# A change to a kernel

A Trainium2 kernel in Tile for eight cores. Each change is traced through the code before it is run; then its result is given, and at the end why.

## The inputs

From the reference program:

~~~python
kernel_name = 'mk_adj_preln_d1_adj_r2_330335'
_drawn_inputs = setup_float32
def setup_float32(seed: int=0):
    np.random.seed(seed)
    _w = jnp.asarray
    def _rec_inputs():
        import jax
        import jax.numpy as jnp
        _gk = jax.random.key(0)
        x = -0.003407 + 1.001 * jax.random.normal(jax.random.fold_in(_gk, 1), (64, 128, 128), jnp.float32)
        _a = jax.random.bernoulli(jax.random.fold_in(_gk, 2), 0.015625, (64, 128, 128))
        _a = jnp.logical_or(_a, jnp.swapaxes(_a, -1, -2))
        _a = jnp.logical_or(_a, jnp.eye(128, dtype=bool))
        _af = _a.astype(jnp.float32)
        _af = _af * jax.random.uniform(jax.random.fold_in(_gk, 3), (64, 128, 128), jnp.float32, 0.05, 1)
        adj = _af
        return (x, adj)
    x, adj = _rec_inputs()
    def _L0_gnn_setup():
        import jax, jax.numpy as jnp
        import numpy as np
        B, S, H, HID = (1, 512, 128, 128)
        LN_EPS = 1e-05
        def _layernorm(y, gamma, beta):
            mu = jnp.mean(y, axis=-1, keepdims=True)
            var = jnp.mean(jnp.square(y - mu), axis=-1, keepdims=True)
            return (y - mu) * jax.lax.rsqrt(var + LN_EPS) * gamma + beta
        key = jax.random.key(0)
        ks = jax.random.split(key, 8)
        x = jax.random.normal(ks[0], (B, S, H), dtype=jnp.float32)
        adj = jax.random.uniform(ks[1], (B, S, S), dtype=jnp.float32)
        W1 = jax.random.normal(ks[2], (2 * H, HID), dtype=jnp.float32) / np.sqrt(2 * H)
        b1 = jnp.zeros((HID,), dtype=jnp.float32)
        W2 = jax.random.normal(ks[3], (HID, HID), dtype=jnp.float32) / np.sqrt(HID)
        b2 = jnp.zeros((HID,), dtype=jnp.float32)
        gamma = jnp.ones((HID,), dtype=jnp.float32)
        beta = jnp.zeros((HID,), dtype=jnp.float32)
        return {'x': x, 'adj': adj, 'W1': W1, 'b1': b1, 'W2': W2, 'b2': b2, 'gamma': gamma, 'beta': beta}
    _L0_gnn_all = _L0_gnn_setup()
    _L0_gnn_in = {k: v for k, v in _L0_gnn_all.items() if k in ('W1', 'b1', 'W2', 'b2', 'gamma', 'beta')}
    del _L0_gnn_all
    return {'x': x, 'adj': adj, 'L0_gnn_W1': _L0_gnn_in['W1'], 'L0_gnn_b1': _L0_gnn_in['b1'], 'L0_gnn_W2': _L0_gnn_in['W2'], 'L0_gnn_b2': _L0_gnn_in['b2'], 'L0_gnn_gamma': _L0_gnn_in['gamma'], 'L0_gnn_beta': _L0_gnn_in['beta']}
def setup_float32(seed=0):
    import zlib
    import numpy as np
    out = dict(_drawn_inputs(seed))
    spreads = {'L0_gnn_b1': (0.0, 0.1),
     'L0_gnn_b2': (0.0, 0.1),
     'L0_gnn_gamma': (1.0, 0.2),
     'L0_gnn_beta': (0.0, 0.1)}
    factors = {}
    for name, (base, spread) in spreads.items():
        noise = np.random.default_rng([zlib.crc32(name.encode()), seed]).standard_normal(out[name].shape)
        drawn = base * np.exp(spread * noise) if base else spread * noise
        out[name] = jnp.asarray(drawn.astype(out[name].dtype))
    for name, factor in factors.items():
        out[name] = (out[name] * factor).astype(out[name].dtype)
    return out
def setup_inputs():
    return {k: jnp.asarray(v).astype(jnp.bfloat16) for k, v in setup_float32(0).items()}
~~~

## The kernel

This version passes the check below.

~~~python
from contextlib import ExitStack
from concourse import mybir
from concourse.bass import MemoryType
from concourse.libnrt import PhysicalAddress
from concourse.replica_groups import get_dma_mask_from_physical, logical_to_physical_core_id
BF = mybir.dt.bfloat16
F32 = mybir.dt.float32
I32 = mybir.dt.int32
U16 = mybir.dt.uint16
ALU = mybir.AluOpType
ACT = mybir.ActivationFunctionType
AX = mybir.AxisListType
LN_EPS = 1e-5
def input_shard_spec():
    c = ("core_a", "core_b", "hbm")
    return {"x": (c, None, None), "adj": (c, None, None)}
def kernel(tc, ins, outs):
    nc = tc.nc
    x, adj = ins["x"], ins["adj"]
    W1, b1, W2, b2 = ins["L0_gnn_W1"], ins["L0_gnn_b1"], ins["L0_gnn_W2"], ins["L0_gnn_b2"]
    gamma, beta = ins["L0_gnn_gamma"], ins["L0_gnn_beta"]
    out = outs[0]
    NB, T = 8, 6
    V = 16 - T
    NP = 2
    GROUPS = [(0, 2), (2, 5), (5, 8)]
    SEND = [(0, 2), (2, 4), (4, 6), (6, 7), (7, 8)]
    with ExitStack() as es:
        const = es.enter_context(tc.sbuf_pool(name="const", bufs=1))
        work = es.enter_context(tc.sbuf_pool(name="work", bufs=2))
        deep = es.enter_context(tc.sbuf_pool(name="deep", bufs=3))
        keep = es.enter_context(tc.sbuf_pool(name="keep", bufs=8))
        dram = es.enter_context(tc.tile_pool(name="dram", bufs=1, space=MemoryType.DRAM))
        psb = es.enter_context(tc.psum_pool(name="psb", bufs=2))
        ps1 = es.enter_context(tc.psum_pool(name="ps1", bufs=1))
        def ctile(name, shape, dt):
            return const.tile(shape, dt, name=name)
        x_sb = ctile("x_sb", [128, NB, 128], BF)
        a_sb = ctile("a_sb", [128, NB, 128], BF)
        w1_sb = ctile("w1_sb", [128, 2, 128], BF)
        w2_sb = ctile("w2_sb", [128, 128], BF)
        rows = ctile("rows", [128, 3, 128], BF)
        cols = ctile("cols", [128, 2], BF)
        lo, hi = GROUPS[0]
        nc.sync.dma_start(out=x_sb[:, lo:hi, :], in_=x[lo:hi].rearrange("b i h -> i b h"))
        nc.scalar.dma_start(out=a_sb[:, lo:hi, :], in_=adj[lo:hi].rearrange("b i j -> i b j"))
        nc.sync.dma_start(out=w1_sb[:], in_=W1[:, :].rearrange("(c h) k -> h c k", c=2))
        nc.sync.dma_start(out=w2_sb[:], in_=W2[:, :])
        for lo, hi in GROUPS[1:]:
            nc.sync.dma_start(out=x_sb[:, lo:hi, :], in_=x[lo:hi].rearrange("b i h -> i b h"))
            nc.sync.dma_start(out=a_sb[:, lo:hi, :], in_=adj[lo:hi].rearrange("b i j -> i b j"))
            if lo == GROUPS[1][0]:
                nc.sync.dma_start(out=rows[:, 0, :], in_=b2[:].partition_broadcast(128))
                nc.sync.dma_start(out=cols[:, 0:1], in_=b1[:].unsqueeze(1))
                nc.sync.dma_start(out=cols[:, 1:2], in_=b2[:].unsqueeze(1))
        for n, v in enumerate((gamma, beta)):
            nc.sync.dma_start(out=rows[:, 1 + n, :], in_=v[:].partition_broadcast(128))
        ident = ctile("ident", [128, 128], BF)
        nc.gpsimd.memset(ident[:], 0.0)
        nc.gpsimd.affine_select(out=ident[:], in_=ident[:], compare_op=ALU.not_equal, fill=1.0,
                                base=0, pattern=[[-1, 128]], channel_multiplier=1)
        def iota(t, pattern, base, cm):
            nc.gpsimd.iota(t[:], pattern=pattern, base=base, channel_multiplier=cm,
                           allow_small_or_imprecise_dtypes=True)
        jrow = ctile("jrow", [128, 128], F32)
        iota(jrow, [[-1, 128]], 127, 0)
        jcol = ctile("jcol", [128, 1], F32)
        iota(jcol, [[0, 1]], 127, -1)
        ecol = ctile("ecol", [128, 1], F32)
        iota(ecol, [[0, 1]], 0, 1)
        vrow = ctile("vrow", [128, V], F32)
        iota(vrow, [[1, V]], 0, 0)
        tri = ctile("tri", [128, 128], BF)
        nc.gpsimd.memset(tri[:], 1.0)
        nc.gpsimd.affine_select(out=tri[:], in_=tri[:], compare_op=ALU.is_ge, fill=0.0,
                                base=0, pattern=[[1, 128]], channel_multiplier=-1)
        fld = ctile("fld", [128, NB, 2, 17], BF)
        nc.gpsimd.memset(fld[:], 0.0)
        H = ctile("H", [128, NB, 129], BF)
        nc.gpsimd.memset(H[:, :, 0:1], 1.0)
        eps = ctile("eps", [128, 1], F32)
        nc.vector.memset(eps[:], LN_EPS)
        ones = ctile("ones", [128, 1], BF)
        nc.vector.memset(ones[:], 1.0 / 128)
        hT = ctile("hT", [128, NB, 128], BF)
        hh = ctile("hh", [128, NB, 2, 128], BF)
        key = ctile("key", [128, NB, 128], F32)
        key2 = ctile("key2", [128, NB, 128], F32)
        mx = ctile("mx", [128, NB, 16], F32)
        ki = ctile("ki", [128, NB, 16], I32)
        ji = ctile("ji", [128, NB, 16], I32)
        sa = ctile("sa", [128, NB], F32)
        xp = ctile("xp", [128, NB, 128], F32)
        def jr(b, t):
            return fld[:, b, 0, t:t + 1]
        def fields(sl, ss):
            nc.vector.tensor_copy(ki[:, sl, ss], mx[:, sl, ss])
            nc.vector.tensor_scalar(ji[:, sl, ss], ki[:, sl, ss], 127, None, op0=ALU.bitwise_and)
            nc.vector.tensor_copy(fld[:, sl, 0, ss], ji[:, sl, ss])
            nc.vector.tensor_scalar(ji[:, sl, ss], ki[:, sl, ss], 7, None, op0=ALU.logical_shift_right)
            nc.vector.tensor_copy(fld[:, sl, 1, ss].bitcast(U16), ji[:, sl, ss])
        def norm(g):
            lo, hi = GROUPS[g]
            n_b = hi - lo
            st = work.tile([128, 3, 6], F32, name="st")
            mv = work.tile([128, 3, 2], F32, name="mv")
            rs = work.tile([128, 2, 3], F32, name="rs")
            for n in range(n_b):
                nc.vector.bn_stats(st[:, n, :], x_sb[:, lo + n, :])
                nc.vector.bn_aggr(mv[:, n, :], st[:, n, :])
            nc.scalar.activation(rs[:, 0, 0:n_b], mv[:, 0:n_b, 1], ACT.Sqrt, bias=eps[:])
            nc.vector.reciprocal(rs[:, 0, 0:n_b], rs[:, 0, 0:n_b])
            nc.vector.scalar_tensor_tensor(rs[:, 1, 0:n_b], mv[:, 0:n_b, 0], -1.0, rs[:, 0, 0:n_b],
                                           op0=ALU.mult, op1=ALU.mult)
            xn = work.tile([128, 3, 128], BF, name="xn")
            pT = ps1.tile([128, 3, 128], BF, name="pT", tag="W")
            for n in range(n_b):
                if g == 0:
                    nc.scalar.activation(xn[:, n, :], x_sb[:, lo + n, :], ACT.Identity,
                                         scale=rs[:, 0, n:n + 1], bias=rs[:, 1, n:n + 1])
                else:
                    nc.gpsimd.tensor_scalar(xn[:, n, :], x_sb[:, lo + n, :], rs[:, 0, n:n + 1],
                                            rs[:, 1, n:n + 1], op0=ALU.mult, op1=ALU.add)
                nc.tensor.transpose(pT[:, n, :], xn[:, n, :], ident[:])
            nc.scalar.activation(hT[:, lo:hi, :], pT[:, 0:n_b, :], ACT.Relu)
            pH = psb.tile([128, 4, 2, 128], F32, name="pH", tag="P")
            for n in range(n_b):
                nc.tensor.matmul(pH[:, n], lhsT=hT[:, lo + n, :], rhs=w1_sb[:], start=True, stop=True)
            nc.scalar.activation(hh[:, lo:hi, 1, :], pH[:, 0:n_b, 1, :], ACT.Copy)
            nc.scalar.activation(hh[:, lo:hi, 0, :], pH[:, 0:n_b, 0, :], ACT.Copy)
        def top(g):
            lo, hi = GROUPS[g]
            nc.vector.scalar_tensor_tensor(key[:, lo:hi, :], a_sb[:, lo:hi, :].bitcast(U16), 128.0,
                                           jrow[:].unsqueeze(1).to_broadcast([128, hi - lo, 128]),
                                           op0=ALU.mult, op1=ALU.add)
            for b in range(lo, hi):
                nc.vector.max(mx[:, b, 0:8], key[:, b, :])
            fields(slice(lo, hi), slice(0, 8))
        jB = {}
        def indices(lo, hi):
            n = (hi - lo) * T
            pJ = ps1.tile([128, 128], BF, name="pJ", tag="W")
            jf = work.tile([128, 3 * T], BF, name="jf")
            nc.vector.tensor_copy(jf[:, 0:n].rearrange("p (b t) -> p b t", t=T), fld[:, lo:hi, 0, 0:T])
            nc.tensor.transpose(pJ[0:n, :], jf[:, 0:n], ident[:])
            jT = work.tile([3 * T, 128], BF, name="jT")
            nc.scalar.activation(jT[0:n, :], pJ[0:n, :], ACT.Copy)
            jd = dram.tile([3 * T, 128], BF, name=f"jd{lo}")
            nc.sync.dma_start(out=jd[0:n, :], in_=jT[0:n, :])
            for b in range(lo, hi):
                jB[b] = keep.tile([128, T, 128], BF, name="jB")
                nc.sync.dma_start(out=jB[b][:].rearrange("p t i -> p (t i)"),
                                  in_=jd[(b - lo) * T:(b - lo + 1) * T, :]
                                  .rearrange("t i -> (t i)").partition_broadcast(128))
        w2c = ctile("w2c", [128, 128], BF)
        w2g = ctile("w2g", [128, 129], BF)
        nc.gpsimd.memset(w2g[:, 128:129], 0.0)
        b2g = ctile("b2g", [128, 128], F32)
        b1c = ctile("b1c", [128, 1], F32)
        b2c = ctile("b2c", [128, 1], F32)
        m2 = ctile("m2", [128, 2], F32)
        def weights():
            nc.vector.reduce_sum(m2[:, 0:1], w2_sb[:], axis=AX.X)
            nc.vector.reduce_sum(m2[:, 1:2], rows[:, 0, :], axis=AX.X)
            nc.vector.tensor_scalar(m2[:], m2[:], 1.0 / 128, None, op0=ALU.mult)
            nc.vector.tensor_scalar(w2c[:], w2_sb[:], m2[:, 0:1], None, op0=ALU.subtract)
            nc.gpsimd.tensor_copy(b1c[:], cols[:, 0:1])
            nc.gpsimd.tensor_scalar(b2c[:], cols[:, 1:2], m2[:, 1:2], None, op0=ALU.subtract)
            nc.gpsimd.tensor_tensor(w2g[:, 0:128], w2c[:], rows[:, 1, :], op=ALU.mult)
            nc.gpsimd.tensor_scalar(b2g[:], rows[:, 0, :], m2[:, 1:2], None, op0=ALU.subtract)
            nc.gpsimd.tensor_tensor(b2g[:], b2g[:], rows[:, 1, :], op=ALU.mult)
        def cuts(n):
            return [(lo, min(lo + 4, n)) for lo in range(0, n, 4)]
        def front(n, jcols, pre, jb=None):
            P = deep.tile([128, 8, 128], BF, name="P")
            if jb is None:
                pA = ps1.tile([128, 8, 128], BF, name="pA", tag="W")
                for t in range(n):
                    nc.tensor.transpose(pA[:, t, :], jcols(t).to_broadcast([128, 128]), ident[:])
                jb = pA
            nc.vector.tensor_scalar(P[:, 0:n, :], jb[:, 0:n, :], jcol[:], None, op0=ALU.is_equal)
            h = deep.tile([128, 8, 128], BF, name="h")
            sq = deep.tile([128, 8, 128], BF, name="sq")
            pP = psb.tile([128, 8, 128], F32, name="pP", tag="P")
            for lo, hi in cuts(n):
                pre(pP, P, lo, hi)
            nc.scalar.activation(h[:, 0:n, :], pP[:, 0:n, :], ACT.Relu, bias=b1c[:])
            pY = ps1.tile([128, 8, 128], F32, name="pY", tag="Y")
            for lo, hi in cuts(n):
                nc.tensor.matmul(pY[:, lo:hi, :], lhsT=w2c[:], rhs=h[:, lo:hi, :], start=True, stop=True)
            nc.scalar.activation(sq[:, 0:n, :], pY[:, 0:n, :], ACT.Square, bias=b2c[:])
            return pP, h, sq
        def back(n, pV, h, sq, aw, sw):
            for t in range(n):
                nc.tensor.matmul(pV[:, t:t + 1], lhsT=sq[:, t, :], rhs=ones[:], start=True, stop=True)
            sd = work.tile([128, 8], F32, name="sd")
            nc.scalar.activation(sd[:, 0:n], pV[:, 0:n], ACT.Sqrt, bias=eps[:])
            nc.vector.reciprocal(sd[:, 0:n], sd[:, 0:n])
            w = work.tile([128, 8], BF, name="w")
            nc.vector.scalar_tensor_tensor(w[:, 0:n], aw, 1.0, sd[:, 0:n], op0=ALU.mult, op1=ALU.mult,
                                           accum_out=sw)
            pW = ps1.tile([128, 8, 128], BF, name="pW", tag="W")
            for t in range(n):
                nc.tensor.transpose(pW[:, t, :], w[:, t:t + 1].to_broadcast([128, 128]), ident[:])
            wh = deep.tile([128, 8, 128], BF, name="wh")
            nc.vector.tensor_tensor(wh[:, 0:n, :], pW[:, 0:n, :], h[:, 0:n, :], op=ALU.mult)
            return w, wh
        state = {}
        def S1(b):
            def pre(pP, P, lo, hi):
                nc.tensor.matmul(pP[:, lo:hi, :], lhsT=w1_sb[:, 0, :],
                                 rhs=hT[:, b, :].unsqueeze(1).to_broadcast([128, hi - lo, 128]),
                                 start=True, stop=False)
                nc.tensor.matmul(pP[:, lo:hi, :], lhsT=hh[:, b, 1, :], rhs=P[:, lo:hi, :],
                                 start=False, stop=True)
            state[b] = front(T, lambda t: jr(b, t), pre, jB.get(b))
        def S2(b):
            pP, h, sq = state[b]
            sw = keep.tile([128, 1], F32, name="sw")
            w, wh = back(T, pP[:, 7, :], h, sq, fld[:, b, 1, 0:T], sw[:])
            whs = keep.tile([128, 3, 128], BF, name="whs")
            nc.gpsimd.tensor_tensor(whs[:], wh[:, 0:3, :], wh[:, 3:6, :], op=ALU.add)
            state[b] = whs, sw
        E = ctile("E", [128, NB, 128], BF)
        ET = ctile("ET", [128, NB, 128], BF)
        Y2 = ctile("Y2", [128, NB, 130], BF)
        sel = ctile("sel", [128, 4, NB, V], F32)
        F = ctile("F", [128, NB, 2, V + 1], F32)
        rk = ctile("rk", [128, NB], F32)
        av = ctile("av", [128, NB], F32)
        jv = ctile("jv", [128, NB], BF)
        c2 = ctile("c2", [128, NB], BF)
        def second():
            for b in range(NB):
                nc.vector.match_replace(key2[:, b, :], mx[:, b, 0:8], key[:, b, :], 0.0)
                nc.vector.max(mx[:, b, 8:16], key2[:, b, :])
            nc.vector.tensor_scalar(sel[:, 0], mx[:, :, T:16], 128.0, None, op0=ALU.is_ge)
            with nc.allow_low_precision("integers below 17"):
                nc.vector.reduce_sum(c2[:], sel[:, 0], axis=AX.X)
            fields(slice(0, NB), slice(8, 16))
        def lists():
            pE = psb.tile([128, NB, 128], F32, name="pE", tag="P")
            for b in range(NB):
                nc.tensor.matmul(pE[:, b, :], lhsT=c2[:, b:b + 1].to_broadcast([128, 128]), rhs=tri[:],
                                 start=True, stop=True)
            pO2 = ps1.tile([128, NB], F32, name="pO2", tag="O")
            nc.tensor.matmul(pO2[:], lhsT=tri[:], rhs=c2[:], start=True, stop=True)
            nc.vector.tensor_scalar(H[:, :, 1:129], pE[:], ecol[:], None, op0=ALU.is_le)
            nc.vector.tensor_tensor(ET[:], H[:, :, 0:128], H[:, :, 1:129], op=ALU.subtract)
            nc.vector.tensor_tensor(fld[:, :, 0, 16], pO2[:], c2[:], op=ALU.subtract)
            pE2 = ps1.tile([128, NB, 128], BF, name="pE2", tag="W")
            for b in range(NB):
                nc.tensor.transpose(pE2[:, b, :], ET[:, b, :], ident[:])
            nc.scalar.activation(E[:], pE2[:], ACT.Copy)
            pF = ps1.tile([128, NB, 2, V + 1], F32, name="pF", tag="O")
            for b in range(NB):
                nc.tensor.matmul(pF[:, b], lhsT=E[:, b, :], rhs=fld[:, b, :, T:17], start=True, stop=True)
            nc.scalar.activation(F[:], pF[:], ACT.Copy)
            nc.vector.tensor_scalar(rk[:], F[:, :, 0, V], -1.0, ecol[:], op0=ALU.mult, op1=ALU.add)
            nc.vector.tensor_tensor(sel[:, 1], vrow[:].unsqueeze(1).to_broadcast([128, NB, V]),
                                    rk[:].unsqueeze(2).to_broadcast([128, NB, V]), op=ALU.is_equal)
            nc.vector.tensor_tensor(sel[:, 2], sel[:, 1], F[:, :, 0, 0:V], op=ALU.mult)
            nc.vector.tensor_tensor(sel[:, 3], sel[:, 1], F[:, :, 1, 0:V], op=ALU.mult)
            with nc.allow_low_precision("integers below 128"):
                nc.vector.reduce_sum(jv[:], sel[:, 2], axis=AX.X)
            nc.vector.reduce_sum(av[:], sel[:, 3], axis=AX.X)
        def residual():
            nc.vector.reduce_sum(sa[:], fld[:, :, 1, 0:16], axis=AX.X)
            for b in range(NB):
                nc.gpsimd.tensor_scalar(xp[:, b, :], rows[:, 2, :], sa[:, b:b + 1], None, op0=ALU.mult)
                nc.gpsimd.tensor_tensor(xp[:, b, :], xp[:, b, :], x_sb[:, b, :], op=ALU.add)
        def edges():
            def pre(pP, P, lo, hi):
                for t in range(lo, hi):
                    nc.tensor.matmul(pP[:, t, :], lhsT=hh[:, t, 0, :], rhs=E[:, t, :],
                                     start=True, stop=False)
                    nc.tensor.matmul(pP[:, t, :], lhsT=hh[:, t, 1, :], rhs=P[:, t, :],
                                     start=False, stop=True)
            _, h, sq = front(NB, lambda t: jv[:, t:t + 1], pre)
            pV = ps1.tile([128, 8], F32, name="pV", tag="O")
            junk = work.tile([128, 1], F32, name="junk")
            w, wh = back(NB, pV, h, sq, av[:], junk[:])
            nc.vector.tensor_copy(Y2[:, :, 128], w[:])
            pY2 = ps1.tile([128, 8, 128], F32, name="pY2", tag="Y")
            for t in range(NB):
                nc.tensor.matmul(pY2[:, t, :], lhsT=wh[:, t, :], rhs=w2g[:, 0:128], start=True, stop=True)
            nc.scalar.activation(Y2[:, :, 0:128], pY2[:], ACT.Copy)
        mine = ctile("mine", [128, NB, 128], BF)
        every = ctile("every", [128, 8, NB, 128], BF)
        def final(b):
            whs, sw = state[b]
            pO = ps1.tile([128, 129], F32, name="pO", tag="O")
            nc.tensor.matmul(pO[:], lhsT=ET[:, b, :], rhs=Y2[:, b, 0:129], start=True, stop=False)
            for t in range(3):
                nc.tensor.matmul(pO[:], lhsT=whs[:, t, :], rhs=w2g[:], start=False, stop=(t == 2))
            t0 = work.tile([128, 128], F32, name="t0")
            s1 = work.tile([128, 1], F32, name="s1")
            nc.vector.tensor_tensor(s1[:], sw[:], pO[:, 128:129], op=ALU.add)
            nc.vector.scalar_tensor_tensor(t0[:], b2g[:], s1[:], pO[:, 0:128], op0=ALU.mult, op1=ALU.add)
            nc.gpsimd.tensor_tensor(mine[:, b, :], t0[:], xp[:, b, :], op=ALU.add)
        out_v = out[:, :, :].rearrange("(r b) i l -> i r b l", r=8)
        norm(0)
        top(0)
        weights()
        S1(0)
        norm(1)
        top(1)
        indices(*GROUPS[1])
        S1(1)
        S2(0)
        norm(2)
        top(2)
        indices(*GROUPS[2])
        S1(2)
        S2(1)
        second()
        S1(3)
        S2(2)
        lists()
        residual()
        S1(4)
        S2(3)
        nc.gpsimd.memset(every[:].bitcast(I32), 0)
        edges()
        with tc.collective(replica_groups=[list(range(8))], shared_outs=[every[:]], sems=len(SEND)) as cc:
            def send(n, last):
                for arm in tc.SwitchCoreId([mybir.EngineType.Pool]):
                    rank = arm.logical % 8
                    if rank:
                        if n is not None:
                            lo, hi = SEND[n]
                            dst = logical_to_physical_core_id(arm.logical - rank, arm.node_id_4, trn_type="TRN2")
                            pa = PhysicalAddress.from_phys(dst)
                            cc.remote_dma(every[:, rank, lo:hi, :], mine[:, lo:hi, :], remote_sem=cc.sems[n],
                                          pid=pa.pnc, routing_id=pa.rid,
                                          dma_engine_mask=get_dma_mask_from_physical(arm.pa.phys, dst))
                    else:
                        if n == 0:
                            cc.wait_entry_barrier(synchronizes=[every[:]])
                        inc = 0
                        for lg in range(1, 8):
                            src = logical_to_physical_core_id(arm.logical + lg, arm.node_id_4, trn_type="TRN2")
                            inc += get_dma_mask_from_physical(src, arm.pa.phys).bit_count()
                        if last is not None:
                            lo, hi = SEND[last]
                            cc.wait_inc(cc.sems[last], inc, acquire=[every[:, :, lo:hi, :]])
                if n is not None:
                    lo, hi = SEND[n]
                    nc.sync.dma_start(out=out_v[:, 0, lo:hi, :], in_=mine[:, lo:hi, :])
                if last is not None:
                    lo, hi = SEND[last]
                    for b in range(lo, hi):
                        nc.sync.dma_start(out=out_v[:, 1:8, b, :], in_=every[:, 1:8, b, :])
            S1(5)
            final(0)
            final(1)
            send(0, None)
            S2(4)
            S1(6)
            final(2)
            final(3)
            send(1, 0)
            S2(5)
            S1(7)
            final(4)
            S2(6)
            final(5)
            send(2, 1)
            S2(7)
            final(6)
            send(3, 2)
            final(7)
            send(4, 3)
            send(None, 4)
~~~

## The check

Each version is built for the chip and then run in the instruction-level simulator with its race detector on. The run must end, and the outputs must be finite and agree with the reference within bounds. A version can fail by a data race, a semaphore race, a deadlock, NaN or inf, wrong values, a read of memory that it has not written, or a refusal by the build. The simulator fills memory that was never written with NaN and refuses most reads of bytes that still belong to an earlier tile. Tile gives a tile its slot at its first write; tiles of one tag take their slots in the order in which the code first writes them, while other ready work may be reordered; a deadlock over slots is found when the kernel is built. The race detector takes semaphore waits and drains, with what follows from them, as order. Queue order serves between TensorE's matmuls and transposes, except in the row-tile case below; on another engine it does not order a compute instruction's write after an earlier compute instruction's read, whatever the distance. It also counts as data races, when nothing orders them, two engines on one PSUM bank and 32-partition quadrant, reads included; two matmuls from different row tiles of one tiling mode into one bank and quadrant; and two Pool instructions in which different Q7 cores both read or both write the same 16 partitions, the cores being counted from each operand's start partition. A wait on an engine's compute instruction covers its earlier compute instructions. Most reads of SBUF or PSUM bytes last written under another tensor's name are refused, padding included.

## Change 1, to the kernel above

~~~diff
--- before.py
+++ after.py
@@ -22,9 +22,9 @@
     out = outs[0]
     NB, T = 8, 6
     V = 16 - T
-    NP = 2
-    GROUPS = [(0, 2), (2, 5), (5, 8)]
-    SEND = [(0, 2), (2, 4), (4, 6), (6, 7), (7, 8)]
+    BIG = float(1 << 23)
+    NORM = [(0, 2), (2, 4), (4, 8)]
+    SEND = [(0, 2), (2, 4), (4, 6), (6, 8)]
     with ExitStack() as es:
         const = es.enter_context(tc.sbuf_pool(name="const", bufs=1))
         work = es.enter_context(tc.sbuf_pool(name="work", bufs=2))
@@ -41,15 +41,14 @@
         w2_sb = ctile("w2_sb", [128, 128], BF)
         rows = ctile("rows", [128, 3, 128], BF)
         cols = ctile("cols", [128, 2], BF)
-        lo, hi = GROUPS[0]
-        nc.sync.dma_start(out=x_sb[:, lo:hi, :], in_=x[lo:hi].rearrange("b i h -> i b h"))
-        nc.scalar.dma_start(out=a_sb[:, lo:hi, :], in_=adj[lo:hi].rearrange("b i j -> i b j"))
-        nc.sync.dma_start(out=w1_sb[:], in_=W1[:, :].rearrange("(c h) k -> h c k", c=2))
-        nc.sync.dma_start(out=w2_sb[:], in_=W2[:, :])
-        for lo, hi in GROUPS[1:]:
+        for n, (lo, hi) in enumerate(NORM):
             nc.sync.dma_start(out=x_sb[:, lo:hi, :], in_=x[lo:hi].rearrange("b i h -> i b h"))
-            nc.sync.dma_start(out=a_sb[:, lo:hi, :], in_=adj[lo:hi].rearrange("b i j -> i b j"))
-            if lo == GROUPS[1][0]:
+            eng = nc.scalar if n == 0 else nc.sync
+            eng.dma_start(out=a_sb[:, lo:hi, :], in_=adj[lo:hi].rearrange("b i j -> i b j"))
+            if n == 0:
+                nc.sync.dma_start(out=w1_sb[:], in_=W1[:, :].rearrange("(c h) k -> h c k", c=2))
+            if n == 1:
+                nc.sync.dma_start(out=w2_sb[:], in_=W2[:, :])
                 nc.sync.dma_start(out=rows[:, 0, :], in_=b2[:].partition_broadcast(128))
                 nc.sync.dma_start(out=cols[:, 0:1], in_=b1[:].unsqueeze(1))
                 nc.sync.dma_start(out=cols[:, 1:2], in_=b2[:].unsqueeze(1))
@@ -63,9 +62,9 @@
             nc.gpsimd.iota(t[:], pattern=pattern, base=base, channel_multiplier=cm,
                            allow_small_or_imprecise_dtypes=True)
         jrow = ctile("jrow", [128, 128], F32)
-        iota(jrow, [[-1, 128]], 127, 0)
+        iota(jrow, [[-1, 128]], (1 << 23) + 127, 0)
         jcol = ctile("jcol", [128, 1], F32)
-        iota(jcol, [[0, 1]], 127, -1)
+        iota(jcol, [[0, 1]], 127 * 512, -512)
         ecol = ctile("ecol", [128, 1], F32)
         iota(ecol, [[0, 1]], 0, 1)
         vrow = ctile("vrow", [128, V], F32)
@@ -87,24 +86,23 @@
         key = ctile("key", [128, NB, 128], F32)
         key2 = ctile("key2", [128, NB, 128], F32)
         mx = ctile("mx", [128, NB, 16], F32)
-        ki = ctile("ki", [128, NB, 16], I32)
-        ji = ctile("ji", [128, NB, 16], I32)
+        sh = ctile("sh", [128, NB, 16], I32)
+        sh16 = sh[:].bitcast(U16).rearrange("p b (t c) -> p b t c", c=2)
+        adjs = sh[:].bitcast(BF).rearrange("p b (t c) -> p b t c", c=2)[:, :, :, 1]
         sa = ctile("sa", [128, NB], F32)
         xp = ctile("xp", [128, NB, 128], F32)
         def jr(b, t):
             return fld[:, b, 0, t:t + 1]
         def fields(sl, ss):
-            nc.vector.tensor_copy(ki[:, sl, ss], mx[:, sl, ss])
-            nc.vector.tensor_scalar(ji[:, sl, ss], ki[:, sl, ss], 127, None, op0=ALU.bitwise_and)
-            nc.vector.tensor_copy(fld[:, sl, 0, ss], ji[:, sl, ss])
-            nc.vector.tensor_scalar(ji[:, sl, ss], ki[:, sl, ss], 7, None, op0=ALU.logical_shift_right)
-            nc.vector.tensor_copy(fld[:, sl, 1, ss].bitcast(U16), ji[:, sl, ss])
+            nc.vector.tensor_scalar(sh[:, sl, ss], mx[:, sl, ss].bitcast(I32), 9, None,
+                                    op0=ALU.logical_shift_left)
+            nc.vector.tensor_copy(fld[:, sl, 0, ss], sh16[:, sl, ss, 0])
         def norm(g):
-            lo, hi = GROUPS[g]
+            lo, hi = NORM[g]
             n_b = hi - lo
-            st = work.tile([128, 3, 6], F32, name="st")
-            mv = work.tile([128, 3, 2], F32, name="mv")
-            rs = work.tile([128, 2, 3], F32, name="rs")
+            st = work.tile([128, 4, 6], F32, name="st")
+            mv = work.tile([128, 4, 2], F32, name="mv")
+            rs = work.tile([128, 2, 4], F32, name="rs")
             for n in range(n_b):
                 nc.vector.bn_stats(st[:, n, :], x_sb[:, lo + n, :])
                 nc.vector.bn_aggr(mv[:, n, :], st[:, n, :])
@@ -112,10 +110,10 @@
             nc.vector.reciprocal(rs[:, 0, 0:n_b], rs[:, 0, 0:n_b])
             nc.vector.scalar_tensor_tensor(rs[:, 1, 0:n_b], mv[:, 0:n_b, 0], -1.0, rs[:, 0, 0:n_b],
                                            op0=ALU.mult, op1=ALU.mult)
-            xn = work.tile([128, 3, 128], BF, name="xn")
-            pT = ps1.tile([128, 3, 128], BF, name="pT", tag="W")
+            xn = work.tile([128, 4, 128], BF, name="xn")
+            pT = ps1.tile([128, 4, 128], BF, name="pT", tag="O")
             for n in range(n_b):
-                if g == 0:
+                if g < 2:
                     nc.scalar.activation(xn[:, n, :], x_sb[:, lo + n, :], ACT.Identity,
                                          scale=rs[:, 0, n:n + 1], bias=rs[:, 1, n:n + 1])
                 else:
@@ -123,13 +121,12 @@
                                             rs[:, 1, n:n + 1], op0=ALU.mult, op1=ALU.add)
                 nc.tensor.transpose(pT[:, n, :], xn[:, n, :], ident[:])
             nc.scalar.activation(hT[:, lo:hi, :], pT[:, 0:n_b, :], ACT.Relu)
-            pH = psb.tile([128, 4, 2, 128], F32, name="pH", tag="P")
+            pH = ps1.tile([128, 4, 2, 128], F32, name="pH", tag="Y")
             for n in range(n_b):
                 nc.tensor.matmul(pH[:, n], lhsT=hT[:, lo + n, :], rhs=w1_sb[:], start=True, stop=True)
-            nc.scalar.activation(hh[:, lo:hi, 1, :], pH[:, 0:n_b, 1, :], ACT.Copy)
-            nc.scalar.activation(hh[:, lo:hi, 0, :], pH[:, 0:n_b, 0, :], ACT.Copy)
+            nc.scalar.activation(hh[:, lo:hi], pH[:, 0:n_b], ACT.Copy)
         def top(g):
-            lo, hi = GROUPS[g]
+            lo, hi = NORM[g]
             nc.vector.scalar_tensor_tensor(key[:, lo:hi, :], a_sb[:, lo:hi, :].bitcast(U16), 128.0,
                                            jrow[:].unsqueeze(1).to_broadcast([128, hi - lo, 128]),
                                            op0=ALU.mult, op1=ALU.add)
@@ -139,13 +136,13 @@
         jB = {}
         def indices(lo, hi):
             n = (hi - lo) * T
-            pJ = ps1.tile([128, 128], BF, name="pJ", tag="W")
-            jf = work.tile([128, 3 * T], BF, name="jf")
+            pJ = ps1.tile([128, 128], BF, name="pJ", tag="O")
+            jf = work.tile([128, 4 * T], BF, name="jf")
             nc.vector.tensor_copy(jf[:, 0:n].rearrange("p (b t) -> p b t", t=T), fld[:, lo:hi, 0, 0:T])
             nc.tensor.transpose(pJ[0:n, :], jf[:, 0:n], ident[:])
-            jT = work.tile([3 * T, 128], BF, name="jT")
+            jT = work.tile([4 * T, 128], BF, name="jT")
             nc.scalar.activation(jT[0:n, :], pJ[0:n, :], ACT.Copy)
-            jd = dram.tile([3 * T, 128], BF, name=f"jd{lo}")
+            jd = dram.tile([4 * T, 128], BF, name=f"jd{lo}")
             nc.sync.dma_start(out=jd[0:n, :], in_=jT[0:n, :])
             for b in range(lo, hi):
                 jB[b] = keep.tile([128, T, 128], BF, name="jB")
@@ -217,7 +214,7 @@
         def S2(b):
             pP, h, sq = state[b]
             sw = keep.tile([128, 1], F32, name="sw")
-            w, wh = back(T, pP[:, 7, :], h, sq, fld[:, b, 1, 0:T], sw[:])
+            w, wh = back(T, pP[:, 7, :], h, sq, adjs[:, b, 0:T], sw[:])
             whs = keep.tile([128, 3, 128], BF, name="whs")
             nc.gpsimd.tensor_tensor(whs[:], wh[:, 0:3, :], wh[:, 3:6, :], op=ALU.add)
             state[b] = whs, sw
@@ -230,61 +227,65 @@
         av = ctile("av", [128, NB], F32)
         jv = ctile("jv", [128, NB], BF)
         c2 = ctile("c2", [128, NB], BF)
-        def second():
-            for b in range(NB):
+        def second(sl):
+            for b in range(sl.start, sl.stop):
                 nc.vector.match_replace(key2[:, b, :], mx[:, b, 0:8], key[:, b, :], 0.0)
                 nc.vector.max(mx[:, b, 8:16], key2[:, b, :])
-            nc.vector.tensor_scalar(sel[:, 0], mx[:, :, T:16], 128.0, None, op0=ALU.is_ge)
+            nc.vector.tensor_scalar(sel[:, 0, sl], mx[:, sl, T:16], BIG + 128, None, op0=ALU.is_ge)
             with nc.allow_low_precision("integers below 17"):
-                nc.vector.reduce_sum(c2[:], sel[:, 0], axis=AX.X)
-            fields(slice(0, NB), slice(8, 16))
-        def lists():
-            pE = psb.tile([128, NB, 128], F32, name="pE", tag="P")
-            for b in range(NB):
-                nc.tensor.matmul(pE[:, b, :], lhsT=c2[:, b:b + 1].to_broadcast([128, 128]), rhs=tri[:],
+                nc.vector.reduce_sum(c2[:, sl], sel[:, 0, sl], axis=AX.X)
+            fields(sl, slice(8, 16))
+            nc.scalar.activation(fld[:, sl, 1, T:16], adjs[:, sl, T:16], ACT.Copy)
+        def lists(sl):
+            bs = range(sl.start, sl.stop)
+            m = len(bs)
+            pE = ps1.tile([128, m, 128], F32, name="pE", tag="O")
+            for n, b in enumerate(bs):
+                nc.tensor.matmul(pE[:, n, :], lhsT=c2[:, b:b + 1].to_broadcast([128, 128]), rhs=tri[:],
                                  start=True, stop=True)
-            pO2 = ps1.tile([128, NB], F32, name="pO2", tag="O")
-            nc.tensor.matmul(pO2[:], lhsT=tri[:], rhs=c2[:], start=True, stop=True)
-            nc.vector.tensor_scalar(H[:, :, 1:129], pE[:], ecol[:], None, op0=ALU.is_le)
-            nc.vector.tensor_tensor(ET[:], H[:, :, 0:128], H[:, :, 1:129], op=ALU.subtract)
-            nc.vector.tensor_tensor(fld[:, :, 0, 16], pO2[:], c2[:], op=ALU.subtract)
-            pE2 = ps1.tile([128, NB, 128], BF, name="pE2", tag="W")
-            for b in range(NB):
-                nc.tensor.transpose(pE2[:, b, :], ET[:, b, :], ident[:])
-            nc.scalar.activation(E[:], pE2[:], ACT.Copy)
-            pF = ps1.tile([128, NB, 2, V + 1], F32, name="pF", tag="O")
-            for b in range(NB):
-                nc.tensor.matmul(pF[:, b], lhsT=E[:, b, :], rhs=fld[:, b, :, T:17], start=True, stop=True)
-            nc.scalar.activation(F[:], pF[:], ACT.Copy)
-            nc.vector.tensor_scalar(rk[:], F[:, :, 0, V], -1.0, ecol[:], op0=ALU.mult, op1=ALU.add)
-            nc.vector.tensor_tensor(sel[:, 1], vrow[:].unsqueeze(1).to_broadcast([128, NB, V]),
-                                    rk[:].unsqueeze(2).to_broadcast([128, NB, V]), op=ALU.is_equal)
-            nc.vector.tensor_tensor(sel[:, 2], sel[:, 1], F[:, :, 0, 0:V], op=ALU.mult)
-            nc.vector.tensor_tensor(sel[:, 3], sel[:, 1], F[:, :, 1, 0:V], op=ALU.mult)
-            with nc.allow_low_precision("integers below 128"):
-                nc.vector.reduce_sum(jv[:], sel[:, 2], axis=AX.X)
-            nc.vector.reduce_sum(av[:], sel[:, 3], axis=AX.X)
-        def residual():
-            nc.vector.reduce_sum(sa[:], fld[:, :, 1, 0:16], axis=AX.X)
-            for b in range(NB):
+            nc.vector.tensor_scalar(H[:, sl, 1:129], pE[:], ecol[:], None, op0=ALU.is_le)
+            pO2 = ps1.tile([128, m], F32, name="pO2", tag="O")
+            nc.tensor.matmul(pO2[:], lhsT=tri[:], rhs=c2[:, sl], start=True, stop=True)
+            nc.vector.tensor_tensor(ET[:, sl], H[:, sl, 0:128], H[:, sl, 1:129], op=ALU.subtract)
+            nc.vector.tensor_tensor(fld[:, sl, 0, 16], pO2[:], c2[:, sl], op=ALU.subtract)
+            pE2 = ps1.tile([128, m, 128], BF, name="pE2", tag="O")
+            for n, b in enumerate(bs):
+                nc.tensor.transpose(pE2[:, n, :], ET[:, b, :], ident[:])
+            nc.scalar.activation(E[:, sl], pE2[:], ACT.Copy)
+            pF = ps1.tile([128, m, 2, V + 1], F32, name="pF", tag="O")
+            for n, b in enumerate(bs):
+                nc.tensor.matmul(pF[:, n], lhsT=E[:, b, :], rhs=fld[:, b, :, T:17], start=True, stop=True)
+            nc.scalar.activation(F[:, sl], pF[:], ACT.Copy)
+            nc.vector.tensor_scalar(rk[:, sl], F[:, sl, 0, V], -1.0, ecol[:], op0=ALU.mult, op1=ALU.add)
+            nc.vector.tensor_tensor(sel[:, 1, sl], vrow[:].unsqueeze(1).to_broadcast([128, m, V]),
+                                    rk[:, sl].unsqueeze(2).to_broadcast([128, m, V]), op=ALU.is_equal)
+            nc.vector.tensor_tensor(sel[:, 2, sl], sel[:, 1, sl], F[:, sl, 0, 0:V], op=ALU.mult)
+            with nc.allow_low_precision("7-bit integers, times 512"):
+                nc.vector.reduce_sum(jv[:, sl], sel[:, 2, sl], axis=AX.X)
+            nc.vector.tensor_tensor(sel[:, 3, sl], sel[:, 1, sl], F[:, sl, 1, 0:V], op=ALU.mult)
+            nc.vector.reduce_sum(av[:, sl], sel[:, 3, sl], axis=AX.X)
+        def residual(sl):
+            nc.vector.reduce_sum(sa[:, sl], adjs[:, sl, :], axis=AX.X)
+            for b in range(sl.start, sl.stop):
                 nc.gpsimd.tensor_scalar(xp[:, b, :], rows[:, 2, :], sa[:, b:b + 1], None, op0=ALU.mult)
                 nc.gpsimd.tensor_tensor(xp[:, b, :], xp[:, b, :], x_sb[:, b, :], op=ALU.add)
-        def edges():
-            def pre(pP, P, lo, hi):
-                for t in range(lo, hi):
-                    nc.tensor.matmul(pP[:, t, :], lhsT=hh[:, t, 0, :], rhs=E[:, t, :],
+        def edges(sl):
+            lo, hi = sl.start, sl.stop
+            m = hi - lo
+            def pre(pP, P, t0, t1):
+                for t in range(t0, t1):
+                    nc.tensor.matmul(pP[:, t, :], lhsT=hh[:, lo + t, 0, :], rhs=E[:, lo + t, :],
                                      start=True, stop=False)
-                    nc.tensor.matmul(pP[:, t, :], lhsT=hh[:, t, 1, :], rhs=P[:, t, :],
+                    nc.tensor.matmul(pP[:, t, :], lhsT=hh[:, lo + t, 1, :], rhs=P[:, t, :],
                                      start=False, stop=True)
-            _, h, sq = front(NB, lambda t: jv[:, t:t + 1], pre)
-            pV = ps1.tile([128, 8], F32, name="pV", tag="O")
+            pP, h, sq = front(m, lambda t: jv[:, lo + t:lo + t + 1], pre)
             junk = work.tile([128, 1], F32, name="junk")
-            w, wh = back(NB, pV, h, sq, av[:], junk[:])
-            nc.vector.tensor_copy(Y2[:, :, 128], w[:])
-            pY2 = ps1.tile([128, 8, 128], F32, name="pY2", tag="Y")
-            for t in range(NB):
+            w, wh = back(m, pP[:, 7, :], h, sq, av[:, sl], junk[:])
+            nc.vector.tensor_copy(Y2[:, sl, 128], w[:, 0:m])
+            pY2 = ps1.tile([128, m, 128], F32, name="pY2", tag="O")
+            for t in range(m):
                 nc.tensor.matmul(pY2[:, t, :], lhsT=wh[:, t, :], rhs=w2g[:, 0:128], start=True, stop=True)
-            nc.scalar.activation(Y2[:, :, 0:128], pY2[:], ACT.Copy)
+            nc.scalar.activation(Y2[:, sl, 0:128], pY2[:], ACT.Copy)
         mine = ctile("mine", [128, NB, 128], BF)
         every = ctile("every", [128, 8, NB, 128], BF)
         def final(b):
@@ -299,29 +300,30 @@
             nc.vector.scalar_tensor_tensor(t0[:], b2g[:], s1[:], pO[:, 0:128], op0=ALU.mult, op1=ALU.add)
             nc.gpsimd.tensor_tensor(mine[:, b, :], t0[:], xp[:, b, :], op=ALU.add)
         out_v = out[:, :, :].rearrange("(r b) i l -> i r b l", r=8)
+        g0, g1 = slice(0, 4), slice(4, 8)
         norm(0)
         top(0)
+        norm(1)
         weights()
+        top(1)
         S1(0)
-        norm(1)
-        top(1)
-        indices(*GROUPS[1])
+        indices(2, 4)
         S1(1)
+        second(g0)
         S2(0)
+        S1(2)
+        lists(g0)
+        S2(1)
+        S1(3)
         norm(2)
+        edges(g0)
         top(2)
-        indices(*GROUPS[2])
-        S1(2)
-        S2(1)
-        second()
-        S1(3)
         S2(2)
-        lists()
-        residual()
+        indices(4, 8)
+        residual(g0)
+        S2(3)
         S1(4)
-        S2(3)
         nc.gpsimd.memset(every[:].bitcast(I32), 0)
-        edges()
         with tc.collective(replica_groups=[list(range(8))], shared_outs=[every[:]], sems=len(SEND)) as cc:
             def send(n, last):
                 for arm in tc.SwitchCoreId([mybir.EngineType.Pool]):
@@ -351,24 +353,27 @@
                     lo, hi = SEND[last]
                     for b in range(lo, hi):
                         nc.sync.dma_start(out=out_v[:, 1:8, b, :], in_=every[:, 1:8, b, :])
-            S1(5)
             final(0)
             final(1)
+            S1(5)
+            second(g1)
+            S2(4)
             send(0, None)
-            S2(4)
-            S1(6)
             final(2)
             final(3)
+            residual(g1)
+            lists(g1)
+            S1(6)
+            S2(5)
             send(1, 0)
-            S2(5)
+            edges(g1)
             S1(7)
+            S2(6)
             final(4)
-            S2(6)
             final(5)
+            S2(7)
             send(2, 1)
-            S2(7)
             final(6)
+            final(7)
             send(3, 2)
-            final(7)
-            send(4, 3)
-            send(None, 4)
+            send(None, 3)
~~~

### Trace

1. Hunks in order.
 - Constants: `BIG` = 2^23, `NORM` groups (0,2),(2,4),(4,8), four `SEND` ranges, so `sems=len(SEND)` is 4.
 - Loads: the same tensors, regrouped over `NORM`.
 - `jrow` gains 2^23, `jcol` is scaled by 512.
 - `ki`, `ji` go; `sh` I32 comes, with views `sh16` and `adjs`; `fields` becomes one shift and one copy.
 - `norm`: tiles of 4, `pT` moves to tag O, `pH` to tag Y, one evacuation.
 - `indices`: `pJ` to tag O, 4*T rows.
 - `S2`: weights read from `adjs`.
 - `second`, `lists`, `residual`, `edges` take a slice; `pE`, `pE2`, `pY2` move to tag O; the edge `pV` becomes `pP[:, 7, :]`.
 - Schedule: `S1`, `S2`, `edges`, `final` and `send` reordered.

2. Key arithmetic. The largest adjacency is 1.0, bits 0x3F80 = 16256; times 128 is 2080768, below 2^23. Adding 2^23 + 127 − j gives an integer under 2^24, exact in fp32, with exponent field 0x4B0 and the integer in the mantissa. `logical_shift_left` by 9 drops sign and exponent: the word becomes (a << 16) + (127−j)*512, and 127*512 = 65024 fits 16 bits. So the high half is the bf16 of a, and the low half is (127−j)*512. The Trainium skill says logical shifts are exact on the 32-bit lane in raw-bit mode, so the exponent bits falling off are harmless.

3. Does the index survive bf16? (127−j) has 7 bits, times a power of two, so the copy to `fld[:, sl, 0, ss]` is exact. `jcol` is 127*512 − 512p, which matches at p = j. `BIG + 128` is 8388736, exact; zero entries reach at most 2^23+127 and fail `is_ge`. `match_replace` writes 0.0, below every key. The values agree.

4. Who writes `adjs` and `fld` row 1? `top` calls `fields(..., slice(0, 8))`, `second` fills 8:16 and then copies `adjs[:, sl, T:16]` into `fld[:, sl, 1, T:16]`. `lists` reads `fld[:, b, :, T:17]`: columns 6..15 written there, row 1 column 16 zero from the memset, row 0 column 16 from `pO2`. `residual(g0)` reads all 16 columns after `second(g0)`; `residual(g1)` follows `second(g1)`. `sh` is read under its own tensor. All are written first.

5. PSUM space. P is two slots of 4 KiB, 4 banks. W: `pA`, `pW` are 8*128*2 = 2 KiB, 1 bank. Y: `pY` and `pH` 4 KiB, 2 banks. O: the largest is `pE` or `pY2`, 4*128*4 = 2 KiB, 1 bank. The sum is 8 banks, exactly what exists. Each matmul output stays in a bank: `pH[:, n]` is 1 KiB, and `pP[:, 0:4, :]` is one bank.

6. Edge `pV`. With m = 4, `cuts(4)` is [(0,4)], so `pP` bank 2 is untouched until `back` writes `pP[:, 7, 0:4]`; only those columns are read. No unwritten read arises.

7. Slots of tag O in `lists`: `pE` written, read into `H`, then `pO2`, read into `fld` column 16, then `pE2`, read into `E`, then `pF`. Each is consumed before the next one's first write has to happen; `pO2`'s reader does not need `pE2`. One slot suffices.

8. Slots of tag P (`psb`, bufs=2). Only `front` allocates `pP` now. The `pP` of `S1(b)` stays in `state[b]` and is used last in `S2(b)`, where `back(T, pP[:, 7, :], ...)` writes it and `Sqrt` reads it. Walk the calls:
 - `S1(0)`: live {0}. `S1(1)`: {0,1}. `S2(0)`: {1}.
 - `S1(2)`: {1,2}. `lists(g0)`: none. `S2(1)`: {2}.
 - `S1(3)`: {2,3}. `norm(2)`: `pT` on O, `pH` on Y, none on P.
 - `edges(g0)`: `front` writes a new `pP`, with 2 and 3 both live. A third tile on two slots.

9. Can reordering rescue it? The edge `pP` must take the slot of `pP` 2, freed only after the `S2(2)` statement `nc.scalar.activation(sd[:, 0:n], pV[:, 0:n], ACT.Sqrt, ...)`. `S2(2)` comes after `edges(g0)` and `top(2)` in the code. Its variance matmuls could run early, since they write into an already live tile. But the `Sqrt` is the first write of `S2(2)`'s `sd`, tag "sd" in `work`. The edge `back` has its own `sd`, written earlier in code order. Tiles of one tag are first written in code order, so `S2(2)`'s `sd` waits for the edge `sd`. The edge `sd` reads the edge `pV`, which is a part of the edge `pP`.

10. The cycle: edge `pP` needs the release of `pP` 2; that release needs `S2(2)`'s `Sqrt`; that needs edge `sd` first; that needs edge `pP`. The other slot, `pP` 3, is freed only by `S2(3)`, whose `sd` is later still. No alternative order exists. In the former code `edges()` ran after `S2(3)` with only `pP` 4 live, so two slots were enough there.

11. Remaining places. `edges(g1)` comes after `S2(5)` with only 6 live, so it fits. `S1(4)` follows `S2(3)`, `S1(5)` precedes `S2(4)` with {4,5}: fine. Deep `h` and `sq` at `edges(g0)` need three slots, which exist. `send(0, None)`, `send(1, 0)`, `send(2, 1)`, `send(3, 2)`, `send(None, 3)` use semaphores 0..3 of four, each waited once. Operands: GpSimd touches no PSUM in the added lines, and `jv`, `c2` reductions stand under `allow_low_precision`. No earlier refusal is visible.

12. Weighing. The value path, bank count and semaphores hold up. The third `pP` at `edges(g0)` with two slots is certain on every schedule and is met while the kernel is built, before any simulation. The forecast is a deadlock over slots of tag P.

Verdict before the run: it deadlocks (chance of passing: 4 in 100).

### Result

The version deadlocked.

~~~text
concourse.bass_interp.DeadlockException: Deadlock detected!
Tile pP_453 (needed by I-454, InstMatmult from kernel.py::277) is waiting for a slot of tag 'P' of pool 'psb' (bufs=2); all of that tag's slots are held by pP_338, pP_403.
If the tiles on a line above must be live at the same time, raise bufs= for their tag or give some of them another tag.
Core 0, ins I-455, InstMatmult from kernel.py::279 deadlocked waiting for instruction I-454, InstMatmult from kernel.py::277 to start in instruction I-455
Core 0, ins I-456, InstMatmult from kernel.py::277 deadlocked waiting for instruction I-455, InstMatmult from kernel.py::279 to start in instruction I-456
Core 0, ins I-457, InstMatmult from kernel.py::279 deadlocked waiting for instruction I-455, InstMatmult from kernel.py::279 to start in instruction I-457
Core 0, ins I-457, InstMatmult from kernel.py::279 deadlocked waiting for instruction I-456, InstMatmult from kernel.py::277 to start in instruction I-457
Core 0, ins I-458, InstMatmult from kernel.py::277 deadlocked waiting for instruction I-455, InstMatmult from kernel.py::279 to start in instruction I-458
Core 0, ins I-459, InstMatmult from kernel.py::279 deadlocked waiting for instruction I-455, InstMatmult from kernel.py::279 to start in instruction I-459
Core 0, ins I-460, InstMatmult from kernel.py::277 deadlocked waiting for instruction I-455, InstMatmult from kernels/tile_own_9
~~~

## Trying a fix

Steps 8 to 10 found this fault: `pP_453`, the tile of `edges(g0)`, waits while `pP_338` and `pP_403`, those of `S1(2)` and `S1(3)`, hold both slots of tag 'P'. `S2(2)` must come before `edges(g0)`; PSUM is full, so `bufs=3` cannot serve.

~~~diff
--- before.py
+++ after.py
@@ -317,7 +317,7 @@
         S1(3)
         norm(2)
+        S2(2)
         edges(g0)
         top(2)
-        S2(2)
         indices(4, 8)
         residual(g0)
~~~

After `S2(2)` only the `pP` of `S1(3)` is live, so `edges(g0)` takes the second slot; `edges(g1)` likewise meets only that of `S1(6)`. `S2(2)` needs `S1(2)` and `top(1)`, both earlier, and its tiles on tags W, `sd` and `w` are short-lived. PSUM stays at 8 banks. The remaining risk is a fault hidden until simulation, in the shifted bit views or the collective's new order; the arithmetic and four semaphores appear sound, so a pass is likely. Chance of passing: 88 in 100.

The patched version passed the check.

The run confirms that the order `S2(2)`, `edges(g0)` builds and that the patched version as a whole passes in the simulator; it was not run on a chip. No part of the change was tested alone. The patch cures the fault and gives up the place of `edges(g0)` and `top(2)` ahead of `S2(2)`: the edge stage's first writes on `W`, `sd`, `w` and `wh` now follow those of `S2(2)`. The try's sentence that `S2(2)` must come before `edges(g0)` is too strict: moving `edges(g0)` before `S1(3)` would also leave only one open tile beside it, that of `S1(2)`. That order was not run.

## Why change 1 failed

The rule is the check's: tiles of one tag are first written in code order, and a tag holds at most `bufs` live tiles. Here the `Sqrt` that would close an open tile itself first-writes an `sd` that must follow the edge `sd`, so no schedule helps. Before the change `edges()` came after `S2(3)`, with one `S1` tile open, which kept its request within the two slots.

On a chip. The build stops while the instructions are being ordered, so no program exists and nothing reaches a chip.

The trace in hindsight. The forecast was right, by the true cause. Step 8 decided it, and steps 9 and 10 closed the cycle.

One side number is false. Step 2 has "exponent field 0x4B0"; for values from 2^23 up to 2^24 the eight-bit exponent field is 0x96 (150), and 0x4B0 is the top twelve bits at 2^23. The shift by 9 still drops sign and exponent.

The bank sum of 8, the key arithmetic and the later live counts recount correctly. The patched version keeps the key and bank layout, so its pass bears them out for the check's inputs, though not each one alone.

To carry over. When a call that takes a tile is moved between calls that open and close tiles of the same tag, count the open tiles at its new place against `bufs`. Then ask whether the closing instruction, or one that it depends on, first-writes a tile of a tag that the moved call must write earlier.
